# A change to a kernel

A Trainium2 kernel in Tile. Each change is traced through the code before it is run; then its result is given, and at the end why.

## The inputs

The reference program's inputs, by name, type and shape:

~~~text
L0_attn_u: float32 [4, 2048, 512]
L0_attn_W_omega: float32 [64, 512]
L0_attn_b_omega: float32 [64]
L0_attn_W_zeta: float32 [64, 512]
L0_attn_b_zeta: float32 [64]
L0_attn_W_B: float32 [128, 512]
L0_attn_b_B: float32 [128]
L0_attn_C: float32 [512, 128]
L0_attn_D_mat: float32 [512, 512]
L0_ffn_W_r: float32 [512, 512]
L0_ffn_W_k: float32 [512, 512]
L0_ffn_W_v: float32 [512, 512]
L0_ffn_mu_r: float32 [512]
L0_ffn_mu_k: float32 [512]
L0_c: float32 [4, 512]
L0_wmod: float32 [512, 3072]
~~~

## The kernel

This version passes the check below.

~~~python
from contextlib import ExitStack
import concourse.bass as bass
import concourse.tile as tile
from concourse import mybir
from concourse.bass import ts
from concourse.masks import make_identity
from concourse._compat import with_exitstack
F32 = mybir.dt.float32
AF = mybir.ActivationFunctionType
ALU = mybir.AluOpType
PSUM = bass.MemoryType.PSUM
DRAM = bass.MemoryType.DRAM
DT = 0.01
OMEGA_MIN = 0.0001
OMEGA_MAX = 100.0
GATE_MIN = 0.25
EPS = 1e-5
P = 128
B, T, D, M = 4, 2048, 512, 64
KC = D // P
W = 256
NT = W // P
Q = B // 2
L = 8
NB = T // W
NCH = W // L
QC = Q * NCH
class Unit:
    def __init__(self, i):
        self.s, self.b = divmod(i, B)
        self.t0 = self.s * W
        self.tag = f"{self.s}_{self.b}"
@with_exitstack
def adaln_layer_kernel(ctx: ExitStack, tc: tile.TileContext, x, x_t, c_t, wmod, w_gate, w_b, b_gate, b_f, c_mat, d_mat,
                       w_r, w_k, w_v, mu_r, mu_k, out):
    nc = tc.nc
    const = ctx.enter_context(tc.tile_pool(name="const", bufs=1))
    dram = ctx.enter_context(tc.tile_pool(name="dram", bufs=1, space=DRAM))
    ident = const.tile([P, P], F32, name="ident")
    make_identity(nc, ident)
    ctx.enter_context(tc.manual_schedule())
    ones = const.tile([P, P], F32, name="ones")
    neg_half = const.tile([P, NT], F32, name="neg_half")
    start = const.tile([P, 2, Q], F32, name="start")
    mod = const.tile([P, 5, KC, B], F32, name="mod")
    gb = const.tile([P, KC, B], F32, name="gb")
    d0 = const.tile([P, B, D], F32, name="d0")
    cg = const.tile([P, B, D], F32, name="cg")
    dg = const.tile([P, B, KC, D], F32, name="dg")
    wgb = const.tile([P, B, KC, 4 * M], F32, name="wgb")
    wvb = const.tile([P, B, KC, D], F32, name="wvb")
    bias = const.tile([P, 2, B], F32, name="bias")
    rs = const.tile([P, B, T // P], F32, name="rs")
    now_f = const.tile([P, B, 2, KC], F32, name="now_f")
    prev_f = const.tile([P, B, 2, KC], F32, name="prev_f")
    first_f = const.tile([P, B, 2, KC], F32, name="first_f")
    carry = const.tile([P, B, KC], F32, name="carry")
    wr = const.tile([P, KC, D], F32, name="wr")
    wk = const.tile([P, KC, D], F32, name="wk")
    bcol = const.tile([P, 2], F32, name="bcol")
    mus = const.tile([P, 2, KC], F32, name="mus")
    omus = const.tile([P, 2, KC], F32, name="omus")
    ct = const.tile([P, KC, B], F32, name="ct")
    sig = const.tile([P, KC, B], F32, name="sig")
    st = const.tile([P, KC, B], F32, name="st")
    p1 = ctx.enter_context(tc.tile_pool(name="p1", bufs=1))
    p2 = ctx.enter_context(tc.tile_pool(name="p2", bufs=2))
    p3 = ctx.enter_context(tc.tile_pool(name="p3", bufs=3))
    ps1 = ctx.enter_context(tc.tile_pool(name="ps1", bufs=1, space=PSUM))
    ps2 = ctx.enter_context(tc.tile_pool(name="ps2", bufs=2, space=PSUM))
    ps3 = ctx.enter_context(tc.tile_pool(name="ps3", bufs=3, space=PSUM))
    def load_transposed(u):
        t = p3.tile([P, KC, W], F32, tag="xt", name=f"xt_{u.tag}")
        for n in range(NT):
            nc.sync.dma_start(t[:, :, ts(n, P)], x_t[u.b, u.t0 // P + n])
        return t
    def tile_stats(src, mv, name):
        stats = p2.tile([P, 6], F32, tag="stats", name=f"stats_{name}")
        nc.vector.bn_stats(stats, src)
        nc.vector.bn_aggr(mv, stats)
    pre_of, f_of, y_of = {}, {}, {}
    class Gates:
        def __init__(self, unit):
            self.u = unit
            self.r = rs[:, unit.b, unit.t0 // P : unit.t0 // P + NT]
        def load(self):
            self.xs = []
            for n in range(NT):
                t = p3.tile([P, D], F32, tag="xs", name=f"xs_{self.u.tag}_{n}")
                nc.sync.dma_start(t, x[self.u.b, self.u.t0 + n * P : self.u.t0 + (n + 1) * P, :])
                self.xs.append(t)
        def norm(self):
            tag = self.u.tag
            mv = p2.tile([P, NT, 2], F32, tag="mv", name=f"mv_a{tag}")
            for n in range(NT):
                tile_stats(self.xs[n], mv[:, n, :], f"a{tag}_{n}")
            var = p2.tile([P, NT], F32, tag="var", name=f"var_{tag}")
            nc.vector.tensor_scalar_add(var, mv[:, :, 1], EPS)
            nc.gpsimd.tensor_tensor(self.r, var, neg_half, ALU.pow)
        def send(self):
            self.row = dram.tile([W], F32, tag=f"st{self.u.tag}", name=f"st_{self.u.tag}")
            nc.sync.dma_start(self.row.rearrange("(n p) -> p n", p=P), self.r)
        def load_t(self):
            self.xt = load_transposed(self.u)
        def spread(self):
            self.bc = p2.tile([P, W], F32, tag="bc", name=f"bc_{self.u.tag}")
            nc.sync.dma_start(self.bc, self.row.unsqueeze(0).broadcast_to([P, W]))
        def spread_now(self, diag):
            self.bc = p2.tile([P, W], F32, tag="bc", name=f"bc_{self.u.tag}")
            pb = ps3.tile([P, W], F32, tag="px", name=f"pb_{self.u.tag}")
            for n in range(NT):
                nc.vector.tensor_scalar_mul(diag[:, ts(n, P)], ident, self.r[:, n : n + 1])
                nc.tensor.matmul(pb[:, ts(n, P)], ones, diag[:, ts(n, P)], start=True, stop=True)
            nc.scalar.copy(self.bc, pb)
        def project(self):
            u = self.u
            s, b = u.s, u.b
            if s not in pre_of:
                pre_of[s] = p2.tile([P, 2, L, Q, NCH], F32, tag="pre", name=f"pre_{s}")
                f_of[s] = p2.tile([P, 2, L, Q, NCH], F32, tag="f", name=f"f_{s}")
            self.pg = ps1.tile([P, 2, W], F32, tag="pg", name=f"pg_{u.tag}")
            for i in range(2):
                for k in range(KC):
                    nc.tensor.matmul(
                        self.pg[:, i, :], wgb[:, b, k, ts(i, P)], self.xt[:, k, :], start=(k == 0), stop=(k == KC - 1)
                    )
        def hand_over(self):
            u = self.u
            s, b = u.s, u.b
            g = p1.tile([P, 2, W], F32, tag="g", name=f"g_{u.tag}")
            nc.vector.tensor_mul(g, self.pg, self.bc.unsqueeze(1).broadcast_to([P, 2, W]))
            q, hs = b // 2, slice((b % 2) * M, (b % 2) * M + M)
            for i, dst in enumerate((pre_of[s], f_of[s])):
                for j in range(2):
                    src = slice(j * M, j * M + M)
                    nc.scalar.activation(
                        dst[hs, j, :, q, :].rearrange("p l c -> p c l"),
                        g[src, i, :].rearrange("p (c l) -> p c l", l=L),
                        AF.Identity,
                        bias=bias[src, i, b : b + 1],
                    )
    def scan(s):
        env = {}
        def soften_act():
            pre = env["pre"] = pre_of[s]
            env["f"] = f_of[s]
            o, z = (pre[:, j].rearrange("p l q c -> p (l q c)") for j in range(2))
            t = env["t"] = p1.tile([P, Q * W], F32, tag="soft", name=f"soft_{s}")
            nc.scalar.activation(t, o, AF.Abs)
            nc.scalar.activation(t, t, AF.Exp, scale=-1.0)
            nc.scalar.activation(z, z, AF.Exp)
            nc.scalar.activation(t, t, AF.Ln, bias=1.0)
        def soften(lo, hi):
            pre, t = env["pre"], env["t"][:, lo:hi]
            o, z = (pre[:, j].rearrange("p l q c -> p (l q c)")[:, lo:hi] for j in range(2))
            nc.vector.scalar_tensor_tensor(o, o, 0.0, t, ALU.max, ALU.add)
            nc.vector.tensor_scalar(o, o, OMEGA_MIN, OMEGA_MAX, ALU.max, ALU.min)
            nc.vector.scalar_tensor_tensor(o, o, DT, o, ALU.mult, ALU.mult)
            nc.vector.tensor_scalar(t, o, DT, 1.0, ALU.mult, ALU.add)
            nc.vector.scalar_tensor_tensor(z, z, 1.0, t, ALU.add, ALU.mult)
            nc.vector.reciprocal(z, z)
        def at(name, kind, l):
            return env[name][:, kind, l].rearrange("p q c -> p (q c)")
        def both(l):
            return env["f"][:, :, l].rearrange("p i q c -> p i (q c)")
        cols = []
        def chunk_step(l):
            new = p2.tile([P, 2, 3, QC], F32, tag="new", name=f"new_{s}_{l}")
            gl, al = at("pre", 0, l), at("pre", 1, l)
            if l == 0:
                nc.scalar.copy(new[:, 0, 0], al)
                nc.scalar.copy(new[:, 1, 1], al)
                nc.scalar.copy(new[:, :, 2], both(0))
                nc.vector.tensor_scalar_mul(new[:, 1, 0], al, DT)
                nc.vector.scalar_tensor_tensor(new[:, 0, 1], al, -1.0, gl, ALU.mult, ALU.mult)
                cols.append(new)
                return
            prev = cols[-1]
            uv = p1.tile([P, 2, 3, QC], F32, tag="uv", name=f"uv_{s}_{l}")
            gv = p1.tile([P, 3, QC], F32, tag="gv", name=f"gv_{s}_{l}")
            nc.vector.tensor_mul(
                uv.rearrange("p i j n -> p (i j) n"),
                prev.rearrange("p i j n -> p (i j) n"),
                al.unsqueeze(1).broadcast_to([P, 6, QC]),
            )
            nc.vector.tensor_mul(gv, uv[:, 1], gl.unsqueeze(1).broadcast_to([P, 3, QC]))
            nc.vector.scalar_tensor_tensor(new[:, 1], uv[:, 0], DT, uv[:, 1], ALU.mult, ALU.add)
            nc.vector.tensor_sub(new[:, 0], uv[:, 0], gv)
            nc.vector.tensor_add(new[:, :, 2, :], new[:, :, 2, :], both(l))
            cols.append(new)
        levels = []
        def join(v):
            if v == 0:
                levels.append(cols[-1])
            low = levels[-1].rearrange("p i j (n two) -> p i j n two", two=2)
            n = QC >> (v + 1)
            early, late = low[:, :, :, :, 0], low[:, :, :, :, 1]
            up = p1.tile([P, 2, 3, n], F32, tag=f"up{v}", name=f"up_{s}_{v}")
            tmp = p1.tile([P, 2, 3, QC // 2], F32, tag="uptmp", name=f"uptmp_{s}_{v}")[:, :, :, :n]
            for i, dst in enumerate((up, tmp)):
                nc.vector.tensor_mul(
                    dst,
                    early[:, i].unsqueeze(1).broadcast_to([P, 2, 3, n]),
                    late[:, :, i, :].unsqueeze(2).broadcast_to([P, 2, 3, n]),
                )
            nc.vector.tensor_add(
                up.rearrange("p i j n -> p (i j) n"),
                up.rearrange("p i j n -> p (i j) n"),
                tmp.rearrange("p i j n -> p (i j) n"),
            )
            nc.vector.tensor_add(up[:, :, 2, :], up[:, :, 2, :], late[:, :, 2, :])
            levels.append(up)
        def apply(dst, m, state, n):
            pr = p1.tile([P, 2, 2, QC // 2], F32, tag="pr", name=f"pr_{s}_{n}_{len(levels)}")[:, :, :, :n]
            nc.vector.tensor_mul(pr, m[:, :, 0:2], state.unsqueeze(1).broadcast_to([P, 2, 2, n]))
            nc.vector.tensor_add(pr[:, :, 0, :], pr[:, :, 0, :], pr[:, :, 1, :])
            nc.vector.tensor_add(dst, pr[:, :, 0, :], m[:, :, 2])
        def fall_start():
            sts = env["sts"] = p1.tile([P, 2, QC], F32, tag="sts", name=f"sts_{s}")
            sc = sts.rearrange("p i (q c) -> p i q c", q=Q)
            nc.vector.tensor_copy(sc[:, :, :, 0], start)
            apply(start, levels.pop(), sc[:, :, :, 0], Q)
        def fall():
            m = levels.pop().rearrange("p i j (n two) -> p i j n two", two=2)[:, :, :, :, 0]
            n = QC >> (len(levels) + 1)
            step = QC // n
            by = env["sts"].rearrange("p i (n r) -> p i n r", r=step)
            apply(by[:, :, :, step // 2], m, by[:, :, :, 0], n)
        def state_step(l):
            prev = env["sts"] if l == 0 else both(l - 1)
            now = both(l)
            uv = p1.tile([P, 2, QC], F32, tag="uv2", name=f"uv2_{s}_{l}")
            uf = p1.tile([P, 2, QC], F32, tag="uf2", name=f"uf2_{s}_{l}")
            gv = p1.tile([P, QC], F32, tag="gv2", name=f"gv2_{s}_{l}")
            nc.vector.tensor_mul(uv, prev, at("pre", 1, l).unsqueeze(1).broadcast_to([P, 2, QC]))
            nc.vector.tensor_mul(gv, uv[:, 1], at("pre", 0, l))
            nc.vector.tensor_add(uf, uv, now)
            nc.vector.tensor_sub(now[:, 0], uf[:, 0], gv)
            nc.vector.scalar_tensor_tensor(now[:, 1], uv[:, 0], DT, uf[:, 1], ALU.mult, ALU.add)
        def by_batch():
            y_of[s] = p2.tile([P, B, W], F32, tag="y", name=f"y_{s}")
            for q in range(Q):
                for i in range(2):
                    t = env["pre"][:, i].rearrange("p l q c -> p (l q c)")[:, ts(q, W)]
                    nc.scalar.copy(t.rearrange("p (c l) -> p l c", l=L), env["f"][:, i, :, q, :])
                    for r in range(2):
                        nc.sync.dma_start(y_of[s][ts(i, M), 2 * q + r, :], t[ts(r, M), :])
        depth = NCH.bit_length() - 1
        return (
            [(soften_act, 0), None]
            + [(lambda h=h: soften(h * W, (h + 1) * W), 3.5) for h in range(2)]
            + [(lambda l=l: chunk_step(l), 1.5 if l else 0.7) for l in range(L)]
            + [(lambda v=v: join(v), 1.0) for v in range(depth)]
            + [(fall_start, 0.8)]
            + [(fall, 0.6) for v in range(depth)]
            + [(lambda l=l: state_step(l), 1.25) for l in range(L)]
            + [None, (by_batch, 0)]
        )
    class Finish:
        def __init__(self, unit):
            self.u, self.tag = unit, f"c{unit.tag}"
        def load(self):
            u = self.u
            self.x = p3.tile([P, NT, D], F32, tag="x", name=f"x_{u.tag}")
            nc.sync.dma_start(self.x, x[u.b, u.t0 : u.t0 + W, :].rearrange("(n p) d -> p n d", p=P))
            self.h = load_transposed(u)
        def shift(self):
            xt = self.x
            nc.gpsimd.tensor_tensor(xt, xt, d0[:, self.u.b, :].unsqueeze(1).broadcast_to([P, NT, D]), ALU.add)
        def attend(self, between):
            xt, h, u = self.x, self.h, self.u
            b = u.b
            mv = p2.tile([P, NT, 2], F32, tag="mv", name=f"mv_{self.tag}")
            for n in range(NT):
                pd = ps3.tile([P, D], F32, tag="px", name=f"pd_{self.tag}_{n}")
                pc = ps3.tile([P, D], F32, tag="px", name=f"pc_{self.tag}_{n}")
                for k in range(KC):
                    nc.tensor.matmul(pd, h[:, k, ts(n, P)], dg[:, b, k, :], start=(k == 0), stop=(k == KC - 1))
                nc.tensor.matmul(pc, y_of[u.s][:, b, ts(n, P)], cg[:, b, :], start=True, stop=True)
                r = rs[:, b, u.t0 // P + n : u.t0 // P + n + 1]
                nc.vector.scalar_tensor_tensor(xt[:, n, :], pd, r, xt[:, n, :], ALU.mult, ALU.add)
                nc.vector.tensor_add(xt[:, n, :], xt[:, n, :], pc)
                tile_stats(xt[:, n, :], mv[:, n, :], f"{self.tag}_{n}")
                if n == 0:
                    between()
            rstd = p2.tile([P, NT], F32, tag="rstd", name=f"rstd_{self.tag}")
            nmr = p2.tile([P, NT], F32, tag="nmr", name=f"nmr_{self.tag}")
            nc.vector.tensor_scalar_add(rstd, mv[:, :, 1], EPS)
            nc.vector.tensor_scalar_mul(nmr, mv[:, :, 0], -1.0)
            nc.gpsimd.tensor_tensor(rstd, rstd, neg_half, ALU.pow)
            nc.gpsimd.tensor_tensor(nmr, nmr, rstd, ALU.mult)
            self.xn = p1.tile([P, NT, D], F32, tag="xn", name=f"xn_{self.tag}")
            for n in range(NT):
                nc.scalar.activation(
                    self.xn[:, n, :], xt[:, n, :], AF.Identity, bias=nmr[:, n : n + 1], scale=rstd[:, n : n + 1]
                )
        def mix(self, between):
            xn, b = self.xn, self.u.b
            mixed = self.mixed = p1.tile([P, 2, KC, W], F32, tag="mixed", name=f"mixed_{self.tag}")
            edge = p2.tile([P, 2, KC], F32, tag="edge", name=f"edge_{self.tag}")
            if self.u.s == 0:
                nc.gpsimd.tensor_copy(edge, first_f[:, b])
            else:
                nc.gpsimd.tensor_tensor(
                    edge, prev_f[:, b], carry[:, b, :].unsqueeze(1).broadcast_to([P, 2, KC]), ALU.mult
                )
            pts = []
            for g in range(KC // 2):
                pt = ps2.tile([P, 2, W], F32, tag="pt", name=f"pt_{self.tag}_{g}")
                for j in range(2):
                    for n in range(NT):
                        nc.tensor.transpose(pt[:, j, ts(n, P)], xn[:, n, ts(2 * g + j, P)], ident)
                pts.append(pt)
            for i in (1, 0):
                for k in (0, 2, 1, 3):
                    pt, m = pts[k // 2][:, k % 2, :], mixed[:, i, k, :]
                    nc.scalar.activation(
                        m, pt, AF.Identity, bias=mod[:, 2, k, b : b + 1], scale=now_f[:, b, i, k : k + 1]
                    )
                    nc.vector.scalar_tensor_tensor(
                        m[:, 1:], pt[:, : W - 1], prev_f[:, b, i, k : k + 1], m[:, 1:], ALU.mult, ALU.add
                    )
                nc.gpsimd.tensor_tensor(mixed[:, i, :, 0], mixed[:, i, :, 0], edge[:, i, :], ALU.add)
                if i == 1:
                    between()
            for g, pt in enumerate(pts):
                nc.vector.tensor_copy(carry[:, b, 2 * g : 2 * g + 2], pt[:, :, W - 1])
        def key(self):
            mixed = self.mixed
            act = self.act = p1.tile([P, KC, W], F32, tag="act", name=f"act_{self.tag}")
            for e in range(KC // 2):
                pk = ps2.tile([P, 2, W], F32, tag="pm", name=f"pk_{self.tag}_{e}")
                for j in range(2):
                    for k in range(KC):
                        nc.tensor.matmul(
                            pk[:, j, :], wk[:, k, ts(2 * e + j, P)], mixed[:, 1, k, :],
                            start=(k == 0), stop=(k == KC - 1),
                        )
                a = act[:, 2 * e : 2 * e + 2, :]
                nc.scalar.activation(a, pk, AF.Relu)
                nc.scalar.activation(a, a, AF.Square)
        def receptance(self):
            mixed = self.mixed
            self.r = []
            for n in range(NT):
                pr = ps2.tile([P, D], F32, tag="pm", name=f"pr_{self.tag}_{n}")
                for k in range(KC):
                    nc.tensor.matmul(pr, mixed[:, 0, k, ts(n, P)], wr[:, k, :], start=(k == 0), stop=(k == KC - 1))
                r = p2.tile([P, D], F32, tag="r", name=f"r_{self.tag}_{n}")
                nc.scalar.activation(r, pr, AF.Sigmoid)
                self.r.append(r)
        def value(self, between):
            act, xt, u = self.act, self.x, self.u
            for n in range(NT):
                pv = ps2.tile([P, D], F32, tag="pm", name=f"pv_{self.tag}_{n}")
                for k in range(KC):
                    nc.tensor.matmul(pv, act[:, k, ts(n, P)], wvb[:, u.b, k, :], start=(k == 0), stop=(k == KC - 1))
                r = self.r[n]
                nc.vector.tensor_mul(r, pv, r)
                nc.vector.tensor_add(r, r, xt[:, n, :])
                nc.sync.dma_start(out[u.b, u.t0 + n * P : u.t0 + (n + 1) * P, :], r)
                if n == 0:
                    between()
    fin = [Finish(Unit(i)) for i in range(NB * B)]
    gts = [Gates(Unit(i)) for i in range(NB * B)]
    def wmod_to(dst, j, pieces=1):
        for h in range(pieces):
            n = KC // pieces
            nc.sync.dma_start(
                dst[:, h * n : (h + 1) * n, :],
                wmod[h * n * P : (h + 1) * n * P, ts(j, D)].rearrange("(k p) n -> p k n", p=P),
            )
        return dst
    nc.sync.dma_start(ct, c_t.rearrange("(k p) b -> p k b", p=P))
    wm_ca = wmod_to(wvb[:, 0], 1, pieces=4)
    room = p1.tile([P, 2, KC, W], F32, tag="mixed", name="room").rearrange("p i k w -> p (i k w)")
    wraw = room[:, : KC * 4 * M].rearrange("p (k i n) -> p k i n", k=KC, i=2)
    craw = room[:, KC * 4 * M : KC * 4 * M + D]
    mag = room[:, KC * 4 * M + D :]
    for i, src in enumerate((w_gate, w_b)):
        nc.scalar.dma_start(wraw[:, :, i, :], src.rearrange("(k p) n -> p k n", p=P))
    nc.scalar.dma_start(bcol[:, 0], b_gate.rearrange("j m -> (j m)"))
    nc.scalar.dma_start(bcol[:, 1], b_f.rearrange("j m -> (j m)"))
    for i, mu in enumerate((mu_r, mu_k)):
        nc.scalar.dma_start(mus[:, i, :], mu.rearrange("(k p) -> p k", p=P))
    nc.vector.memset(ones, 1.0)
    nc.vector.memset(neg_half, -0.5)
    nc.vector.memset(start, 0.0)
    nc.scalar.activation(sig, ct, AF.Sigmoid)
    nc.vector.tensor_mul(st, ct, sig)
    gts[0].load()
    wm_ga = wmod_to(wvb[:, 1], 2)
    wm_sa = wmod_to(wvb[:, 2], 0)
    gts[0].load_t()
    dm = [
        p2.tile([P, KC // 2, D], F32, tag="y", name="dm0"),
        p1.tile([P, KC // 2, D], F32, tag="act", name="dm1"),
    ]
    for h in range(2):
        nc.scalar.dma_start(dm[h], d_mat[h * D // 2 : (h + 1) * D // 2, :].rearrange("(k p) n -> p k n", p=P))
    nc.scalar.dma_start(craw, c_mat)
    def mod_rows(wm, j):
        pr = ps2.tile([P, D], F32, tag="pm", name=f"pmod{j}")
        for k in range(KC):
            nc.tensor.matmul(pr[:B, :], st[:, k, :], wm[:, k, :], start=(k == 0), stop=(k == KC - 1))
        return pr
    def mod_row(pr, j, plus):
        row = p2.tile([P, D], F32, tag="r", name=f"mrow{j}")
        nc.scalar.activation(row[:B, :], pr[:B, :], AF.Identity, bias=float(plus))
        return row
    def mod_cols(row, j, dst):
        pt = ps2.tile([P, KC, B], F32, tag="pt", name=f"pmt{j}")
        for k in range(KC):
            nc.tensor.transpose(pt[:, k, :], row[:B, ts(k, P)], ident[:B, :B])
        nc.vector.tensor_copy(dst, pt)
    def broadcast_rows(dst, rows, name):
        there = dram.tile([B, D], F32, tag=name, name=name)
        nc.sync.dma_start(there, rows)
        nc.sync.dma_start(dst, there.unsqueeze(0).broadcast_to([P, B, D]))
    def shared_weights(b):
        pw = ps3.tile([P, 4 * M], F32, tag="px", name=f"pw{b}")
        for k in range(KC):
            nc.tensor.matmul(
                pw, mod[:, 4, k, b : b + 1].broadcast_to([P, P]), wraw[:, k].rearrange("p i n -> p (i n)"),
                start=(k == 0), stop=(k == KC - 1),
            )
        for k in range(KC):
            nc.vector.scalar_tensor_tensor(
                wgb[:, b, k, :], wraw[:, k].rearrange("p i n -> p (i n)"), mod[:, 1, k, b : b + 1], pw,
                ALU.mult, ALU.subtract,
            )
    ga = wvb[:, 3]
    def d_gate(b):
        for h in range(2):
            nc.gpsimd.tensor_tensor(
                dg[:, b, 2 * h : 2 * h + 2, :], dm[h], ga[:, b, :].unsqueeze(1).broadcast_to([P, KC // 2, D]), ALU.mult
            )
    def d_centre(b):
        pm = ps3.tile([P, D], F32, tag="px", name=f"pdm{b}")
        for k in range(KC):
            nc.tensor.matmul(
                pm, mod[:, 4, k, b : b + 1].broadcast_to([P, P]), dg[:, b, k, :], start=(k == 0), stop=(k == KC - 1)
            )
        for k in range(KC):
            nc.vector.scalar_tensor_tensor(
                dg[:, b, k, :], dg[:, b, k, :], mod[:, 1, k, b : b + 1], pm, ALU.mult, ALU.subtract
            )
    def d_rows():
        pr = ps2.tile([P, D], F32, tag="pm", name="pd0")
        for k in range(KC):
            nc.tensor.matmul(pr[:B, :], mod[:, 0, k, :], dm[k // 2][:, k % 2, :], start=(k == 0), stop=(k == KC - 1))
        row = p2.tile([P, D], F32, tag="r", name="d0row")
        nc.vector.tensor_mul(row[:B, :], pr[:B, :], mag[:B, :])
        broadcast_rows(d0, row[:B, :], "rowsd")
    def shift_factors():
        nc.vector.tensor_scalar(omus, mus, -1.0, 1.0, ALU.mult, ALU.add)
        for b in range(B):
            scale = mod[:, 3, :, b].unsqueeze(1).broadcast_to([P, 2, KC])
            shift = mod[:, 2, :, b].unsqueeze(1).broadcast_to([P, 2, KC])
            nc.gpsimd.tensor_tensor(now_f[:, b], mus, scale, ALU.mult)
            nc.gpsimd.tensor_tensor(prev_f[:, b], omus, scale, ALU.mult)
            nc.gpsimd.tensor_tensor(first_f[:, b], omus, shift, ALU.mult)
        nc.vector.tensor_scalar_mul(first_f, first_f, -1.0)
    side = []
    def take(budget):
        if side and side[0] is None:
            side.pop(0)
        while side and side[0] is not None and budget > 0:
            f, cost = side.pop(0)
            f()
            budget -= cost
    pr = mod_rows(wm_ca, 1)
    row = mod_row(pr, 1, 1.0)
    mod_cols(row, 1, mod[:, 1])
    nc.vector.tensor_scalar_mul(mod[:, 4], mod[:, 1], 1.0 / D)
    wm_cb = wmod_to(wvb[:, 0], 4)
    gts[0].norm()
    pr = mod_rows(wm_ga, 2)
    gts[1].load()
    gts[1].load_t()
    shared_weights(0)
    sgn = p2.tile([P, D], F32, tag="r", name="sgn2")
    nc.vector.tensor_scalar(sgn[:B, :], pr[:B, :], 0.0, 2.0, ALU.is_ge, ALU.mult)
    nc.scalar.activation(mag[:B, :], pr[:B, :], AF.Abs)
    nc.vector.tensor_scalar_max(mag[:B, :], mag[:B, :], GATE_MIN)
    nc.vector.scalar_tensor_tensor(mag[:B, :], sgn[:B, :], 1.0, mag[:B, :], ALU.subtract, ALU.mult)
    pr = mod_rows(wm_sa, 0)
    broadcast_rows(ga, mag[:B, :], "rows2")
    wm_sb = wmod_to(wvb[:, 1], 3)
    gts[2].load()
    gts[2].load_t()
    diag = p1.tile([P, B, W], F32, tag="xn", name="diag")
    gts[0].spread_now(diag[:, 0])
    row = mod_row(pr, 0, 0.0)
    shared_weights(1)
    mod_cols(row, 0, mod[:, 0])
    gts[0].project()
    gts[1].norm()
    pb = ps2.tile([P, 2, B], F32, tag="pt", name="pbias")
    for i in range(2):
        for k in range(KC):
            nc.tensor.matmul(pb[:, i, :], wraw[:, k, i, :], mod[:, 0, k, :], start=(k == 0), stop=(k == KC - 1))
    nc.vector.tensor_add(bias, pb, bcol.unsqueeze(2).broadcast_to([P, 2, B]))
    gts[0].hand_over()
    gts[1].spread_now(diag[:, 1])
    shared_weights(2)
    gts[2].norm()
    wm_gb = wmod_to(wvb[:, 2], 5)
    gts[3].load()
    gts[3].load_t()
    gts[1].project()
    gts[1].hand_over()
    gts[2].spread_now(diag[:, 2])
    shared_weights(3)
    gts[3].norm()
    for b in range(2):
        d_gate(b)
    gts[2].project()
    gts[2].hand_over()
    gts[3].spread_now(diag[:, 3])
    for b in range(B):
        nc.gpsimd.tensor_tensor(cg[:, b, :], craw, ga[:, b, :], ALU.mult)
    for b in range(2, B):
        d_gate(b)
    gts[4].load()
    gts[4].load_t()
    gts[3].project()
    gts[3].hand_over()
    for dst, src in ((wk, w_k), (wr, w_r)):
        nc.scalar.dma_start(dst, src.rearrange("(k p) n -> p k n", p=P))
    side += scan(0)
    d_centre(0)
    d_rows()
    gts[4].norm()
    gts[4].send()
    gts[5].load()
    d_centre(1)
    take(1)
    gts[5].norm()
    gts[5].send()
    gts[5].load_t()
    gts[4].spread()
    pr = mod_rows(wm_cb, 4)
    row = mod_row(pr, 4, 1.0)
    mod_cols(row, 4, mod[:, 3])
    pr = mod_rows(wm_sb, 3)
    row = mod_row(pr, 3, 0.0)
    mod_cols(row, 3, mod[:, 2])
    take(6)
    gts[4].project()
    pr = mod_rows(wm_gb, 5)
    row = mod_row(pr, 5, 0.0)
    gts[6].load()
    gts[5].spread()
    gts[6].load_t()
    take(4)
    gts[4].hand_over()
    mod_cols(row, 5, gb)
    gsgn = const.tile([P, KC, B], F32, name="gsgn")
    nc.vector.tensor_scalar(gsgn, gb, 0.0, 2.0, ALU.is_ge, ALU.mult)
    nc.scalar.activation(gb, gb, AF.Abs)
    nc.vector.tensor_scalar_max(gb, gb, GATE_MIN)
    nc.vector.scalar_tensor_tensor(gb, gsgn, 1.0, gb, ALU.subtract, ALU.mult)
    shift_factors()
    wn = p1.tile([P, KC, D], F32, tag="mixed", name="wn")
    nc.sync.dma_start(wn, w_v.rearrange("(k p) n -> p k n", p=P))
    def value_weights(b):
        for k in range(KC):
            t = p2.tile([P, D], F32, tag="r", name=f"wvs_{b}_{k}")
            nc.scalar.mul(t, wn[:, k, :], gb[:, k, b : b + 1])
            pt = ps2.tile([P, KC, P], F32, tag="pt", name=f"pwv_{b}_{k}")
            for e in range(KC):
                nc.tensor.transpose(pt[:, e, :], t[:, ts(e, P)], ident)
            nc.scalar.copy(wvb[:, b, :, ts(k, P)], pt)
    take(4)
    gts[6].norm()
    gts[6].send()
    gts[5].project()
    take(3)
    gts[5].hand_over()
    gts[7].load()
    gts[6].spread()
    value_weights(0)
    fin[0].load()
    take(6)
    gts[7].norm()
    gts[7].send()
    gts[6].project()
    value_weights(1)
    take(4)
    gts[6].hand_over()
    value_weights(2)
    gts[7].load_t()
    gts[7].spread()
    fin[0].shift()
    take(100)
    take(1)
    value_weights(3)
    fin[0].attend(lambda: None)
    fin[1].load()
    gts[7].project()
    d_centre(2)
    gts[7].hand_over()
    gts[8].load()
    gts[8].norm()
    gts[8].send()
    gts[8].load_t()
    gts[9].load()
    side += scan(1)
    take(0.1)
    fin[0].mix(fin[1].shift)
    gts[8].spread()
    for i, f in enumerate(fin):
        at = i % B
        ahead = fin[i + 1] if i + 1 < len(fin) else None
        g = gts[i + 8] if i + 8 < len(gts) else None
        g1 = gts[i + 9] if i + 9 < len(gts) else None
        if at == B - 1:
            take(100)
        if i + 2 < len(fin):
            fin[i + 2].load()
        if i + 10 < len(gts):
            gts[i + 10].load()
        f.key()
        if i == 0:
            d_centre(3)
        if g1:
            g1.norm()
            g1.send()
        if at == B - 2:
            left = sum(e[1] for e in side if e)
            a, a2, b_, c = 0.45 * left, 0.11 * left, 0.33 * left, 0.11 * left
        else:
            a, a2, b_, c = 5.5, 1.2, 4.0, 1.2
        take(a)
        if ahead:
            ahead.attend(lambda: take(a2))
        take(b_)
        f.receptance()
        if ahead:
            ahead.mix(fin[i + 2].shift if i + 2 < len(fin) else lambda: None)
        if g1:
            g1.load_t()
            g1.spread()
        if g:
            g.project()
            g.hand_over()
        f.value(lambda: take(c))
        if at == B - 1 and i + 8 < len(gts):
            assert not side
            side += scan(i // B + 2)
            take(0.1)
_OUT = ((B, T, D), "float32")
def kernel(**inputs):
    import numpy as _np
    import concourse.bacc as _bacc
    import concourse.tile as _tile
    from concourse import mybir as _mybir
    from concourse.bass_utils import run_bass_kernel_spmd as _run
    g = {k: _np.asarray(v) for k, v in inputs.items()}
    laid = {
        "x": g["L0_attn_u"],
        "x_t": g["L0_attn_u"].reshape(B, T // P, P, KC, P).transpose(0, 1, 4, 3, 2),
        "c_t": g["L0_c"].T,
        "wmod": g["L0_wmod"],
        "w_gate": _np.concatenate([g["L0_attn_W_omega"], g["L0_attn_W_zeta"]], axis=0).T,
        "w_b": g["L0_attn_W_B"].T,
        "b_gate": _np.stack([g["L0_attn_b_omega"], g["L0_attn_b_zeta"]]),
        "b_f": g["L0_attn_b_B"].reshape(2, M),
        "c_mat": g["L0_attn_C"].T,
        "d_mat": g["L0_attn_D_mat"].T,
        "w_r": g["L0_ffn_W_r"].T,
        "w_k": g["L0_ffn_W_k"].T,
        "w_v": g["L0_ffn_W_v"],
        "mu_r": g["L0_ffn_mu_r"],
        "mu_k": g["L0_ffn_mu_k"],
    }
    nc = _bacc.Bacc("TRN2", target_bir_lowering=False, num_devices=1)
    arrays, args = {}, []
    for name, a in laid.items():
        a = _np.ascontiguousarray(a)
        arrays[f"in_{name}_dram"] = a
        args.append(nc.dram_tensor(f"in_{name}_dram", a.shape, _mybir.dt.from_np(a.dtype), kind="ExternalInput").ap())
    dt = _mybir.dt.from_np(_np.dtype(_OUT[1]))
    args.append(nc.dram_tensor("out_0_dram", _OUT[0], dt, kind="ExternalOutput").ap())
    with _tile.TileContext(nc) as tc:
        adaln_layer_kernel(tc, *args)
    r = _run(nc, [arrays], core_ids=[0])
    return r.results[0]["out_0_dram"]
~~~

## The check

Each version is built for the chip and then run in the instruction-level simulator with its race detector on. The run must end, and the outputs must be finite and agree with the reference within bounds. A version can fail by a data race, a semaphore race, a deadlock, NaN or inf, wrong values, a read of memory that it has not written, or a refusal by the build. The simulator fills memory that was never written with NaN and refuses most reads of bytes that still belong to an earlier tile. Tile gives a tile its slot at its first write; tiles of one tag take their slots in the order in which the code first writes them, while other ready work may be reordered; a deadlock over slots is found when the kernel is built.

## Change 1, to the kernel above

~~~diff
--- before.py
+++ after.py
@@ -83,6 +83,11 @@
         def __init__(self, unit):
             self.u = unit
             self.r = rs[:, unit.b, unit.t0 // P : unit.t0 // P + NT]
+        def load_pair(self):
+            t = p3.tile([P, NT, D], F32, tag="x", name=f"xs_{self.u.tag}")
+            u = self.u
+            nc.sync.dma_start(t, x[u.b, u.t0 : u.t0 + W, :].rearrange("(n p) d -> p n d", p=P))
+            self.xs = [t[:, n, :] for n in range(NT)]
         def load(self):
             self.xs = []
             for n in range(NT):
@@ -105,12 +110,15 @@
         def spread(self):
             self.bc = p2.tile([P, W], F32, tag="bc", name=f"bc_{self.u.tag}")
             nc.sync.dma_start(self.bc, self.row.unsqueeze(0).broadcast_to([P, W]))
-        def spread_now(self, diag):
+        def diagonal(self):
+            self.diag = p3.tile([P, D], F32, tag="xs", name=f"diag_{self.u.tag}")
+            for n in range(NT):
+                nc.vector.tensor_scalar_mul(self.diag[:, ts(n, P)], ident, self.r[:, n : n + 1])
+        def spread_now(self):
             self.bc = p2.tile([P, W], F32, tag="bc", name=f"bc_{self.u.tag}")
             pb = ps3.tile([P, W], F32, tag="px", name=f"pb_{self.u.tag}")
             for n in range(NT):
-                nc.vector.tensor_scalar_mul(diag[:, ts(n, P)], ident, self.r[:, n : n + 1])
-                nc.tensor.matmul(pb[:, ts(n, P)], ones, diag[:, ts(n, P)], start=True, stop=True)
+                nc.tensor.matmul(pb[:, ts(n, P)], ones, self.diag[:, ts(n, P)], start=True, stop=True)
             nc.scalar.copy(self.bc, pb)
         def project(self):
             u = self.u
@@ -267,18 +275,30 @@
         def shift(self):
             xt = self.x
             nc.gpsimd.tensor_tensor(xt, xt, d0[:, self.u.b, :].unsqueeze(1).broadcast_to([P, NT, D]), ALU.add)
+        def direct(self, n):
+            u = self.u
+            pd = ps3.tile([P, D], F32, tag="px", name=f"pd_{self.tag}_{n}")
+            for k in range(KC):
+                nc.tensor.matmul(pd, self.h[:, k, ts(n, P)], dg[:, u.b, k, :], start=(k == 0), stop=(k == KC - 1))
+            return pd
+        def add_direct(self, n, pd):
+            u, xt = self.u, self.x[:, n, :]
+            r = rs[:, u.b, u.t0 // P + n : u.t0 // P + n + 1]
+            nc.vector.scalar_tensor_tensor(xt, pd, r, xt, ALU.mult, ALU.add)
+        def early(self):
+            for n in range(NT):
+                self.add_direct(n, self.direct(n))
+            self.has_direct = True
+        has_direct = False
         def attend(self, between):
-            xt, h, u = self.x, self.h, self.u
-            b = u.b
+            xt, u = self.x, self.u
             mv = p2.tile([P, NT, 2], F32, tag="mv", name=f"mv_{self.tag}")
             for n in range(NT):
-                pd = ps3.tile([P, D], F32, tag="px", name=f"pd_{self.tag}_{n}")
+                pd = None if self.has_direct else self.direct(n)
                 pc = ps3.tile([P, D], F32, tag="px", name=f"pc_{self.tag}_{n}")
-                for k in range(KC):
-                    nc.tensor.matmul(pd, h[:, k, ts(n, P)], dg[:, b, k, :], start=(k == 0), stop=(k == KC - 1))
-                nc.tensor.matmul(pc, y_of[u.s][:, b, ts(n, P)], cg[:, b, :], start=True, stop=True)
-                r = rs[:, b, u.t0 // P + n : u.t0 // P + n + 1]
-                nc.vector.scalar_tensor_tensor(xt[:, n, :], pd, r, xt[:, n, :], ALU.mult, ALU.add)
+                nc.tensor.matmul(pc, y_of[u.s][:, u.b, ts(n, P)], cg[:, u.b, :], start=True, stop=True)
+                if pd is not None:
+                    self.add_direct(n, pd)
                 nc.vector.tensor_add(xt[:, n, :], xt[:, n, :], pc)
                 tile_stats(xt[:, n, :], mv[:, n, :], f"{self.tag}_{n}")
                 if n == 0:
@@ -373,32 +393,39 @@
         return dst
     nc.sync.dma_start(ct, c_t.rearrange("(k p) b -> p k b", p=P))
     wm_ca = wmod_to(wvb[:, 0], 1, pieces=4)
-    room = p1.tile([P, 2, KC, W], F32, tag="mixed", name="room").rearrange("p i k w -> p (i k w)")
-    wraw = room[:, : KC * 4 * M].rearrange("p (k i n) -> p k i n", k=KC, i=2)
-    craw = room[:, KC * 4 * M : KC * 4 * M + D]
-    mag = room[:, KC * 4 * M + D :]
+    wraw = p1.tile([P, KC, 2, 2 * M], F32, tag="xn", name="wraw")
     for i, src in enumerate((w_gate, w_b)):
         nc.scalar.dma_start(wraw[:, :, i, :], src.rearrange("(k p) n -> p k n", p=P))
     nc.scalar.dma_start(bcol[:, 0], b_gate.rearrange("j m -> (j m)"))
     nc.scalar.dma_start(bcol[:, 1], b_f.rearrange("j m -> (j m)"))
-    for i, mu in enumerate((mu_r, mu_k)):
-        nc.scalar.dma_start(mus[:, i, :], mu.rearrange("(k p) -> p k", p=P))
+    dm = [
+        p2.tile([P, KC // 2, D], F32, tag="y", name="dm0"),
+        p1.tile([P, KC // 2, D], F32, tag="act", name="dm1"),
+    ]
+    room = p2.tile([P, 2, D], F32, tag="y", name="room")
+    craw, mag = room[:, 0, :], room[:, 1, :]
     nc.vector.memset(ones, 1.0)
     nc.vector.memset(neg_half, -0.5)
     nc.vector.memset(start, 0.0)
     nc.scalar.activation(sig, ct, AF.Sigmoid)
     nc.vector.tensor_mul(st, ct, sig)
-    gts[0].load()
-    wm_ga = wmod_to(wvb[:, 1], 2)
-    wm_sa = wmod_to(wvb[:, 2], 0)
-    gts[0].load_t()
-    dm = [
-        p2.tile([P, KC // 2, D], F32, tag="y", name="dm0"),
-        p1.tile([P, KC // 2, D], F32, tag="act", name="dm1"),
-    ]
     for h in range(2):
         nc.scalar.dma_start(dm[h], d_mat[h * D // 2 : (h + 1) * D // 2, :].rearrange("(k p) n -> p k n", p=P))
     nc.scalar.dma_start(craw, c_mat)
+    for i, mu in enumerate((mu_r, mu_k)):
+        nc.scalar.dma_start(mus[:, i, :], mu.rearrange("(k p) -> p k", p=P))
+    wn = p1.tile([P, KC, D], F32, tag="mixed", name="wn")
+    nc.scalar.dma_start(wn, w_v.rearrange("(k p) n -> p k n", p=P))
+    gts[0].load_pair()
+    wm_sa = wmod_to(wvb[:, 2], 0)
+    gts[0].load_t()
+    gts[1].load_pair()
+    wm_ga = wmod_to(wvb[:, 1], 2)
+    gts[1].load_t()
+    gts[2].load_pair()
+    gts[2].load_t()
+    gts[3].load_pair()
+    wm_cb = wmod_to(wvb[:, 0], 4)
     def mod_rows(wm, j):
         pr = ps2.tile([P, D], F32, tag="pm", name=f"pmod{j}")
         for k in range(KC):
@@ -415,8 +442,8 @@
         nc.vector.tensor_copy(dst, pt)
     def broadcast_rows(dst, rows, name):
         there = dram.tile([B, D], F32, tag=name, name=name)
-        nc.sync.dma_start(there, rows)
-        nc.sync.dma_start(dst, there.unsqueeze(0).broadcast_to([P, B, D]))
+        nc.gpsimd.dma_start(there, rows)
+        nc.gpsimd.dma_start(dst, there.unsqueeze(0).broadcast_to([P, B, D]))
     def shared_weights(b):
         pw = ps3.tile([P, 4 * M], F32, tag="px", name=f"pw{b}")
         for k in range(KC):
@@ -430,11 +457,12 @@
                 ALU.mult, ALU.subtract,
             )
     ga = wvb[:, 3]
-    def d_gate(b):
-        for h in range(2):
-            nc.gpsimd.tensor_tensor(
-                dg[:, b, 2 * h : 2 * h + 2, :], dm[h], ga[:, b, :].unsqueeze(1).broadcast_to([P, KC // 2, D]), ALU.mult
-            )
+    def d_gate(b, h):
+        nc.gpsimd.tensor_tensor(
+            dg[:, b, 2 * h : 2 * h + 2, :], dm[h], ga[:, b, :].unsqueeze(1).broadcast_to([P, KC // 2, D]), ALU.mult
+        )
+    def c_gate(b):
+        nc.gpsimd.tensor_tensor(cg[:, b, :], craw, ga[:, b, :], ALU.mult)
     def d_centre(b):
         pm = ps3.tile([P, D], F32, tag="px", name=f"pdm{b}")
         for k in range(KC):
@@ -461,6 +489,24 @@
             nc.gpsimd.tensor_tensor(prev_f[:, b], omus, scale, ALU.mult)
             nc.gpsimd.tensor_tensor(first_f[:, b], omus, shift, ALU.mult)
         nc.vector.tensor_scalar_mul(first_f, first_f, -1.0)
+    def value_weights(jobs):
+        parts = []
+        def scaled(b, k):
+            t = p2.tile([P, D], F32, tag="r", name=f"wvs_{b}_{k}")
+            nc.scalar.mul(t, wn[:, k, :], gb[:, k, b : b + 1])
+            return t
+        def turned(b, k, t):
+            pt = ps2.tile([P, KC, P], F32, tag="pt", name=f"pwv_{b}_{k}")
+            for e in range(KC):
+                nc.tensor.transpose(pt[:, e, :], t[:, ts(e, P)], ident)
+            return pt
+        for j, (b, k) in enumerate(jobs):
+            if j == 0:
+                parts.append(scaled(b, k))
+            pt = turned(b, k, parts[j])
+            if j + 1 < len(jobs):
+                parts.append(scaled(*jobs[j + 1]))
+            nc.scalar.copy(wvb[:, b, :, ts(k, P)], pt)
     side = []
     def take(budget):
         if side and side[0] is None:
@@ -473,143 +519,129 @@
     row = mod_row(pr, 1, 1.0)
     mod_cols(row, 1, mod[:, 1])
     nc.vector.tensor_scalar_mul(mod[:, 4], mod[:, 1], 1.0 / D)
-    wm_cb = wmod_to(wvb[:, 0], 4)
     gts[0].norm()
-    pr = mod_rows(wm_ga, 2)
-    gts[1].load()
-    gts[1].load_t()
     shared_weights(0)
-    sgn = p2.tile([P, D], F32, tag="r", name="sgn2")
-    nc.vector.tensor_scalar(sgn[:B, :], pr[:B, :], 0.0, 2.0, ALU.is_ge, ALU.mult)
-    nc.scalar.activation(mag[:B, :], pr[:B, :], AF.Abs)
-    nc.vector.tensor_scalar_max(mag[:B, :], mag[:B, :], GATE_MIN)
-    nc.vector.scalar_tensor_tensor(mag[:B, :], sgn[:B, :], 1.0, mag[:B, :], ALU.subtract, ALU.mult)
+    shared_weights(1)
+    gts[0].diagonal()
+    shared_weights(2)
     pr = mod_rows(wm_sa, 0)
-    broadcast_rows(ga, mag[:B, :], "rows2")
-    wm_sb = wmod_to(wvb[:, 1], 3)
-    gts[2].load()
-    gts[2].load_t()
-    diag = p1.tile([P, B, W], F32, tag="xn", name="diag")
-    gts[0].spread_now(diag[:, 0])
     row = mod_row(pr, 0, 0.0)
-    shared_weights(1)
+    gts[0].spread_now()
     mod_cols(row, 0, mod[:, 0])
-    gts[0].project()
     gts[1].norm()
     pb = ps2.tile([P, 2, B], F32, tag="pt", name="pbias")
     for i in range(2):
         for k in range(KC):
             nc.tensor.matmul(pb[:, i, :], wraw[:, k, i, :], mod[:, 0, k, :], start=(k == 0), stop=(k == KC - 1))
     nc.vector.tensor_add(bias, pb, bcol.unsqueeze(2).broadcast_to([P, 2, B]))
+    gts[0].project()
+    gts[1].diagonal()
+    gts[2].norm()
     gts[0].hand_over()
-    gts[1].spread_now(diag[:, 1])
-    shared_weights(2)
-    gts[2].norm()
+    pr = mod_rows(wm_ga, 2)
+    gts[2].diagonal()
+    sgn = p2.tile([P, D], F32, tag="r", name="sgn2")
+    nc.vector.tensor_scalar(sgn[:B, :], pr[:B, :], 0.0, 2.0, ALU.is_ge, ALU.mult)
+    nc.scalar.activation(mag[:B, :], pr[:B, :], AF.Abs)
+    nc.vector.tensor_scalar_max(mag[:B, :], mag[:B, :], GATE_MIN)
+    nc.vector.scalar_tensor_tensor(mag[:B, :], sgn[:B, :], 1.0, mag[:B, :], ALU.subtract, ALU.mult)
+    gts[3].norm()
+    broadcast_rows(ga, mag[:B, :], "rows2")
+    gts[3].load_t()
+    wm_sb = wmod_to(wvb[:, 1], 3)
     wm_gb = wmod_to(wvb[:, 2], 5)
-    gts[3].load()
-    gts[3].load_t()
+    gts[4].load()
+    gts[4].load_t()
+    gts[1].spread_now()
     gts[1].project()
+    gts[3].diagonal()
     gts[1].hand_over()
-    gts[2].spread_now(diag[:, 2])
     shared_weights(3)
-    gts[3].norm()
-    for b in range(2):
-        d_gate(b)
+    gts[2].spread_now()
     gts[2].project()
     gts[2].hand_over()
-    gts[3].spread_now(diag[:, 3])
-    for b in range(B):
-        nc.gpsimd.tensor_tensor(cg[:, b, :], craw, ga[:, b, :], ALU.mult)
-    for b in range(2, B):
-        d_gate(b)
-    gts[4].load()
-    gts[4].load_t()
+    for b in range(2):
+        d_gate(b, 0)
+        d_gate(b, 1)
+        c_gate(b)
+    gts[3].spread_now()
     gts[3].project()
-    gts[3].hand_over()
-    for dst, src in ((wk, w_k), (wr, w_r)):
-        nc.scalar.dma_start(dst, src.rearrange("(k p) n -> p k n", p=P))
-    side += scan(0)
-    d_centre(0)
-    d_rows()
     gts[4].norm()
     gts[4].send()
     gts[5].load()
-    d_centre(1)
-    take(1)
+    gts[5].load_t()
+    fin[0].load()
+    gts[3].hand_over()
+    d_rows()
+    side += scan(0)
+    take(0.1)
+    for dst, src in ((wk, w_k), (wr, w_r)):
+        nc.scalar.dma_start(dst, src.rearrange("(k p) n -> p k n", p=P))
+    d_centre(0)
     gts[5].norm()
     gts[5].send()
-    gts[5].load_t()
     gts[4].spread()
+    take(7)
     pr = mod_rows(wm_cb, 4)
-    row = mod_row(pr, 4, 1.0)
-    mod_cols(row, 4, mod[:, 3])
+    row4 = mod_row(pr, 4, 1.0)
     pr = mod_rows(wm_sb, 3)
-    row = mod_row(pr, 3, 0.0)
-    mod_cols(row, 3, mod[:, 2])
-    take(6)
-    gts[4].project()
+    row3 = mod_row(pr, 3, 0.0)
+    d_centre(1)
+    mod_cols(row4, 4, mod[:, 3])
+    mod_cols(row3, 3, mod[:, 2])
+    take(3.5)
     pr = mod_rows(wm_gb, 5)
-    row = mod_row(pr, 5, 0.0)
-    gts[6].load()
-    gts[5].spread()
-    gts[6].load_t()
-    take(4)
-    gts[4].hand_over()
-    mod_cols(row, 5, gb)
+    row5 = mod_row(pr, 5, 0.0)
+    mod_cols(row5, 5, gb)
     gsgn = const.tile([P, KC, B], F32, name="gsgn")
     nc.vector.tensor_scalar(gsgn, gb, 0.0, 2.0, ALU.is_ge, ALU.mult)
     nc.scalar.activation(gb, gb, AF.Abs)
     nc.vector.tensor_scalar_max(gb, gb, GATE_MIN)
     nc.vector.scalar_tensor_tensor(gb, gsgn, 1.0, gb, ALU.subtract, ALU.mult)
     shift_factors()
-    wn = p1.tile([P, KC, D], F32, tag="mixed", name="wn")
-    nc.sync.dma_start(wn, w_v.rearrange("(k p) n -> p k n", p=P))
-    def value_weights(b):
-        for k in range(KC):
-            t = p2.tile([P, D], F32, tag="r", name=f"wvs_{b}_{k}")
-            nc.scalar.mul(t, wn[:, k, :], gb[:, k, b : b + 1])
-            pt = ps2.tile([P, KC, P], F32, tag="pt", name=f"pwv_{b}_{k}")
-            for e in range(KC):
-                nc.tensor.transpose(pt[:, e, :], t[:, ts(e, P)], ident)
-            nc.scalar.copy(wvb[:, b, :, ts(k, P)], pt)
-    take(4)
+    gts[4].project()
+    take(3)
+    gts[4].hand_over()
+    fin[1].load()
+    gts[5].spread()
+    fin[0].shift()
+    fin[1].shift()
+    jobs = [(b, k) for b in range(B) for k in range(KC)]
+    value_weights(jobs[:4])
+    fin[0].early()
+    take(4.5)
+    gts[5].project()
+    take(2)
+    gts[5].hand_over()
+    value_weights(jobs[4:8])
+    gts[6].load()
+    gts[6].load_t()
+    take(5)
     gts[6].norm()
     gts[6].send()
-    gts[5].project()
-    take(3)
-    gts[5].hand_over()
+    fin[1].early()
+    value_weights(jobs[8:12])
+    take(100)
+    take(1)
+    value_weights(jobs[12:])
+    gts[6].spread()
     gts[7].load()
-    gts[6].spread()
-    value_weights(0)
-    fin[0].load()
-    take(6)
+    gts[6].project()
+    fin[0].attend(lambda: None)
+    d_gate(2, 0)
+    gts[6].hand_over()
     gts[7].norm()
     gts[7].send()
-    gts[6].project()
-    value_weights(1)
-    take(4)
-    gts[6].hand_over()
-    value_weights(2)
     gts[7].load_t()
+    fin[0].mix(lambda: d_gate(2, 1))
+    c_gate(2)
+    d_gate(3, 0)
+    d_gate(3, 1)
+    c_gate(3)
     gts[7].spread()
-    fin[0].shift()
-    take(100)
-    take(1)
-    value_weights(3)
-    fin[0].attend(lambda: None)
-    fin[1].load()
-    gts[7].project()
-    d_centre(2)
-    gts[7].hand_over()
     gts[8].load()
-    gts[8].norm()
-    gts[8].send()
     gts[8].load_t()
     gts[9].load()
-    side += scan(1)
-    take(0.1)
-    fin[0].mix(fin[1].shift)
-    gts[8].spread()
     for i, f in enumerate(fin):
         at = i % B
         ahead = fin[i + 1] if i + 1 < len(fin) else None
@@ -623,6 +655,14 @@
             gts[i + 10].load()
         f.key()
         if i == 0:
+            d_centre(2)
+            gts[7].project()
+            gts[7].hand_over()
+            side += scan(1)
+            take(0.1)
+            gts[8].norm()
+            gts[8].send()
+        if i == 1:
             d_centre(3)
         if g1:
             g1.norm()
@@ -639,6 +679,8 @@
         f.receptance()
         if ahead:
             ahead.mix(fin[i + 2].shift if i + 2 < len(fin) else lambda: None)
+        if i == 0:
+            gts[8].spread()
         if g1:
             g1.load_t()
             g1.spread()
~~~

### Trace

1. Hunks in order.
- `load_pair` is new: it puts a `[P, NT, D]` tile on p3 tag "x", which `Finish.load` also uses.
- `diagonal` is new: it puts a `[P, D]` tile on p3 tag "xs". `spread_now` now only does the matmuls and the copy.
- `direct`, `add_direct` and `early` split `attend`. `has_direct` skips the D product, and the PSUM tag is still "px".
- `wraw` moves to p1 tag "xn". `craw` and `mag` move to `room`, a `[P, 2, D]` tile on p2 tag "y". `dm` is allocated earlier, and `wn` is loaded earlier on tag "mixed".
- `broadcast_rows` moves to the gpsimd DMA queue.
- `d_gate(b, h)` and `c_gate(b)` are split up. `value_weights(jobs)` is pipelined.
- The prologue is reordered: units 2 and 3 of the gates come after `fin[0].attend`.
- The loop head at i == 0 takes `d_centre(2)`, unit 7's project and hand_over, `scan(1)` and unit 8's norm. `d_centre(3)` moves to i == 1.

2. Tag "x", 3 slots. First writes run xs_0, xs_1, xs_2, xs_3, x of fin[0], x of fin[1], x of fin[2]. The 4th waits for `gts[0].norm()`, which needs only loads already ahead on the sync queue. fin[0] needs xs_1 freed by `gts[1].norm()`, and fin[1] needs xs_2 freed by `gts[2].norm()`. Nothing earlier on the vector queue needs those loads. No cycle.

3. Tag "xs", 3 slots. Is `diag3` stuck? The order is diag0, diag1, diag2, xs4_0, xs4_1, diag3. xs4_1 needs diag1 freed by the matmul of `gts[1].spread_now()`. diag3, on the vector queue, needs diag2 freed by `gts[2].spread_now()`, written later. TensorE before that has unit 1's projection (pg0 already read by `gts[0].hand_over()`) and `shared_weights(3)`, whose px slot held pw2, read by earlier vector work. pb2 takes pb0's bank after a scalar copy. None of it needs vector work after diag3, so that wait resolves.

4. Tag "xt", 3 slots. The order is xt0 to xt5, h0, h1, xt6, xt7, xt8, h2. xt3 waits on project 0, xt4 on project 1, xt5 on project 2, h0 on project 3 and h1 on project 4. xt6 and xt8 wait on `fin[0].early()` and `fin[1].early()`, xt7 waits on project 5, and h2 waits on project 6. Each release is written before the tile that needs it, or lies on TensorE with no dependence on it. `attend` no longer reads `h` for fin[0] and fin[1].

5. Tags "xn" and "mixed", one slot each. `wraw` is last read by `shared_weights(3)`, before `xn_c0_0`. `wn` is last read by `value_weights(jobs[12:])`, before `mixed` of fin[0]. In `value_weights`, "r" holds the current part and the next one, two slots; the transposes of part j come before `scaled` of j + 1. This closes.

6. The DMAs in `broadcast_rows` sit on gpsimd. The second reads what the first wrote. The Trainium skill's DMA page says the same queue does not order them and that the completion semaphore does. Both go through the tile `there`, so Tile records the dependence and makes the wait. The rows are `[B, D]`, plain fp32, with no cast. Legal on that queue.

7. Tag "y", p2, 2 slots. First writes: `dm0` and `room` (craw by `nc.scalar.dma_start(craw, c_mat)`). The third tile of the tag is `y_0`, `[P, B, W]`, written by the DMAs of `by_batch` for scan 0. Which event frees a slot?
- `dm0` is read by every `d_gate(b, 0)` and by `d_rows`. Its last reader is `d_gate(3, 0)`.
- `room` is read through `craw` by every `c_gate(b)`. Its last reader is `c_gate(3)`.

8. Where are those readers? After `gts[3].project()` only b = 0 and 1 are done. Then comes `take(100)`, which drains the state steps and stops at None; `take(1)` pops the None and runs `by_batch`. Next come `value_weights(jobs[12:])`, `fin[0].attend(lambda: None)`, `d_gate(2, 0)`, `fin[0].mix(...)` with `d_gate(2, 1)`, `c_gate(2)`, `d_gate(3, 0)`, `d_gate(3, 1)` and `c_gate(3)`. Both slots of "y" are therefore still held when `y_0` must be first written.

9. Can gpsimd reach `d_gate(3, 0)` without `y_0`? `attend` issues `nc.tensor.matmul(pc, y_of[u.s][...], ...)`, which reads `y_0`. The vector add of `pc` and the statistics follow, and then `nc.gpsimd.tensor_tensor(rstd, rstd, neg_half, ALU.pow)` waits for `rstd`. That gpsimd instruction stands ahead of `d_gate(2, 0)` and `d_gate(3, 0)`. The edge work in `mix` also stands ahead of `d_gate(3, 0)`. The ring is: `y_0` waits for dm0's slot; the slot waits for `d_gate(3, 0)` on gpsimd; that stands behind the pow; the pow waits for the statistics; those wait for `pc`; `pc` waits for `y_0`. The body runs under `tc.manual_schedule()`, so the written order should stand. What that call does inside is not printed. If ready gpsimd work could pass the pow, the ring would open, since the `d_gate` operands do not need `y_0`.

10. In the version before, `room` was on "mixed" and all `d_gate` calls preceded `scan(0)`, so dm0 was free before `y_0`. The ring comes from this change.

11. A second fault lies in `ga = wvb[:, 3]`. `value_weights(jobs[12:])` covers b = 3, k = 0 to 3, and `nc.scalar.copy(wvb[:, b, :, ts(k, P)], pt)` overwrites all of `wvb[:, 3]`. `d_gate(2, 0)` and the rest read `ga[:, 2, :]` and `ga[:, 3, :]` afterwards. They would get gated value weights in place of the gate rows, in written order and properly waited for. `dg` and `cg` for batches 2 and 3 would be finite and wrong, from `fin[2]` on.

12. Remaining places. `act` of fin[0] needs dm1, freed by `d_gate(3, 1)`, written before `f.key()`. `d_centre(2)` at i = 0 comes before `fin[2].attend` at i = 1, and `d_centre(3)` at i = 1 comes before `fin[3].attend` at i = 2. `gts[7].hand_over()` comes before `scan(1)`. `pre_2` needs `pre_0`, read by `by_batch`. All in order.

13. Weighing. Two faults are found. The slot ring on "y" is met when slots are allocated, before any value exists, and it holds as long as the gpsimd order is the written one. The overwritten `ga` would show only in a version that gets past that. The forecast is a deadlock over the two "y" slots, found at the build, with wrong values as the second possibility should gpsimd work be reordered.

Verdict before the run: it deadlocks (chance of passing: 2 in 100).

### Result

The version deadlocked.

~~~text
DeadlockException: Deadlock detected!
Tile xs_0_3_151 (needed by I-152, InstDMACopy from kernel.py::89) is waiting for a slot of tag 'x' of pool 'p3' (bufs=3); all of that tag's slots are held by xs_0_0_134, xs_0_1_140, xs_0_2_146.
If the tiles on a line above must be live at the same time, raise bufs= for their tag or give some of them another tag.
  line 728, in kernel: with _tile.TileContext(nc) as tc:
~~~

## Trying a fix

The message says that `xs_0_3`, in `load_pair`, waits for a "x" slot while `xs_0_0`, `xs_0_1` and `xs_0_2` hold all three. Step 2 missed why. The change moved `wm_cb = wmod_to(wvb[:, 0], 4)` above `mod_rows(wm_ca, 1)`, so those matmuls read `wvb[:, 0]` after the reload. The reload stands behind `gts[3].load_pair()` on the sync queue. That load waits for `gts[0].norm()`, which stands behind `mod_cols` on the vector queue, which waits for the matmuls. The reload must follow its block's last reader; a fourth slot would leave the wrong columns. Step 11 names the same slip in `ga`, and step 9 the hidden "y" ring. Placing the gates of batches 2 and 3 before `take(100)` cures both.

~~~diff
--- before.py
+++ after.py
@@ -426,5 +426,4 @@
     gts[2].load_t()
     gts[3].load_pair()
-    wm_cb = wmod_to(wvb[:, 0], 4)
     def mod_rows(wm, j):
         pr = ps2.tile([P, D], F32, tag="pm", name=f"pmod{j}")
@@ -520,4 +519,5 @@
     mod_cols(row, 1, mod[:, 1])
     nc.vector.tensor_scalar_mul(mod[:, 4], mod[:, 1], 1.0 / D)
+    wm_cb = wmod_to(wvb[:, 0], 4)
     gts[0].norm()
     shared_weights(0)
@@ -622,4 +622,8 @@
     fin[1].early()
     value_weights(jobs[8:12])
+    for b in range(2, B):
+        d_gate(b, 0)
+        d_gate(b, 1)
+        c_gate(b)
     take(100)
     take(1)
@@ -629,14 +633,9 @@
     gts[6].project()
     fin[0].attend(lambda: None)
-    d_gate(2, 0)
     gts[6].hand_over()
     gts[7].norm()
     gts[7].send()
     gts[7].load_t()
-    fin[0].mix(lambda: d_gate(2, 1))
-    c_gate(2)
-    d_gate(3, 0)
-    d_gate(3, 1)
-    c_gate(3)
+    fin[0].mix(lambda: None)
     gts[7].spread()
     gts[8].load()
~~~

The first matmuls now need only `wm_ca`, so `gts[0].norm()` can free a "x" slot. The moved gates need only early operands, free `dm0` and `room` before `y_0`, and read `ga` before its overwrite. No tile grows. The remaining risk is another slot ring: `diag3` needs `gts[2].spread_now()`, and `xs_2_1_1`, the second tile of `gts[9].load()`, needs `gts[8].norm()` inside the loop. Both releases appear reachable, so a pass is likely. Chance of passing: 87 in 100.

The patched version passed the check.

The run confirms that the patched version has no slot ring and gives values within bounds; it was not run on a chip. The patch cures the fault, and in moving the reload it adds no order beyond what the block's reader needs. It gives up the placing of the batch 2 and 3 gates among `fin[0].attend` and `fin[0].mix`. No run tested the gate hunks alone, so the "y" ring and the overwritten `ga` stay read from the code.

## Why change 1 failed

The deciding rule is that a tracked read follows the last write written before it. `wm_ca` and `wm_cb` are only two names for `wvb[:, 0]`, so a read through either name depends on whichever load was written last before that read. It comes from Tile's dependence tracking, which goes by the bytes accessed in written order.

Before the change, `wm_cb` was loaded after `mod_rows(wm_ca, 1)`, and `gts[3].load()` came later still, so neither could hold up that read.

On a chip. The build stops while the instructions are being ordered, so no program exists and nothing reaches a chip.

The trace in hindsight. The forecast deadlock came, but by a wrong cause: the message names tag "x" of `p3`, not the "y" slots. In step 2, "Nothing earlier on the vector queue needs those loads" holds for the loads into "x" alone; `mod_cols` needs a load that stands behind the blocked one. The claim that `gts[0].norm()` "needs only loads already ahead on the sync queue" holds for its operands alone; in its place on the vector queue it also waits for the reload, which stands behind the 4th load. The "No cycle" that closes the step is false.

Step 1 is false in saying that units 2 and 3 of the gates come after `fin[0].attend`: `gts[2]` and `gts[3]` are projected and handed over well before it, and of their gating work only the `d_gate`, `c_gate` and `d_centre` calls for batches 2 and 3 follow it.

Step 13 counts two faults and misses the overwrite of `wvb[:, 0]`. Its forecast of a deadlock over the two "y" slots did not come true, since the build stopped on "x" first.

The "y" ring (steps 7 to 9) and the overwritten `ga` (step 11) follow from the code, the ring on condition that the written order on gpsimd stands. The patched version removed both before any run could show them.

To carry over. When a load is hoisted in a hand-ordered kernel, check whether its destination is an alias whose earlier contents are still to be read, as `wvb[:, 0]` is here. Then trace whether the release of any slot wait ahead of it on that queue depends on that load.
